# A change to a kernel

A Trainium2 kernel in raw Bass. Each change is traced through the code before it is run; then its result is given, and at the end why.

## The inputs

The reference program's inputs, by name, type and shape:

~~~text
x: float32 [4, 512, 128]
ctx_1024: float32 [4, 154, 128]
mask_Bx1xSxS2_ik1: int32 [4, 1, 512, 154]
L0_attn_Wk: float32 [128, 128]
L0_attn_Wq: float32 [128, 128]
L0_attn_Wv: float32 [128, 128]
L0_xattn_wq: float32 [128, 128]
L0_xattn_bq: float32 [128]
L0_xattn_wk: float32 [128, 128]
L0_xattn_bk: float32 [128]
L0_xattn_wv: float32 [128, 128]
L0_xattn_bv: float32 [128]
L0_xattn_wo: float32 [128, 128]
L0_xattn_bo: float32 [128]
L0_ffn_Wq: float32 [128, 128]
L0_ffn_bq: float32 [128]
L0_ffn_Wk: float32 [128, 128]
L0_ffn_bk: float32 [128]
L0_ffn_Wv: float32 [128, 128]
L0_ffn_bv: float32 [128]
L0_ffn_Wo: float32 [128, 128]
L0_ffn_bo: float32 [128]
L0_ffn_Wg: float32 [128, 8]
L0_ffn_bg: float32 [8]
L0_ffn_W1: float32 [8, 128, 512]
L0_ffn_b1: float32 [8, 512]
L0_ffn_W2: float32 [8, 512, 128]
L0_ffn_b2: float32 [8, 128]
L0_ffn_g1: float32 [128]
L0_ffn_be1: float32 [128]
L0_ffn_g2: float32 [128]
L0_ffn_be2: float32 [128]
~~~

## The kernel

This version passes the check below. Parts that the changes do not touch are left out, as marked.

~~~python
from contextlib import ExitStack
import numpy as np
import concourse.bass as bass
from concourse import mybir
F32 = mybir.dt.float32
F32R = mybir.dt.float32r
BF16 = mybir.dt.bfloat16
I32 = mybir.dt.int32
ALU = mybir.AluOpType
ACT = mybir.ActivationFunctionType
AX = mybir.AxisListType
P = 128
B = 4
# ... lines 14 to 39 left out
    for which, slots in enumerate(((1, 2), (3,), (1, 3), (2,))):
# ... lines 41 to 72 left out
class Own:
    def __init__(self, eng, sem):
        self.eng, self.sem, self.n = eng, sem, 0
    def inc(self, ins):
        self.n += 1
        return ins.then_inc(self.sem, 1)
    def wait(self):
        if self.n:
            self.eng.wait_ge(self.sem, self.n)
# ... lines 82 to 95 left out
NT = (2 * S + NE * (P - 1)) // P
YG = 4
NG = -(-NT // YG)
# ... lines 99 to 105 left out
PLACES_BEHIND = (1, YG + 1, 2 * YG + 1)
OUT_AFTER = 12
# ... lines 108 to 140 left out
def gap_groups(label):
    return [i // YG for i in gap_downs(label) if i % YG == YG - 1 or i == NT - 1]
# ... lines 143 to 156 left out
def w_loads(n):
    return sum(w_slot(m) == w_slot(n) for m in range(n + 1))
# ... lines 159 to 162 left out
def b2_loads(n):
    return sum(min(YG, NT - YG * (m % NG)) for m in range(n % 2, n + 1, 2))
TILES_BEFORE_F = gap_tiles("o3").stop
GROUPS_BEFORE_F = TILES_BEFORE_F // YG
assert GROUPS_BEFORE_F * YG == TILES_BEFORE_F
# ... lines 168 to 171 left out
def build(nc, x, ctx_in, mask, w, consts, experts_in, xs_dram, ys_dram, row_dram, yt_dram, out):
    stack = ExitStack()
    with stack:
        def sb(name, shape, dt=F32):
            return stack.enter_context(nc.sbuf_tensor(name, shape, dt))
        def sem(name):
            return stack.enter_context(nc.semaphore(name))
# ... lines 179 to 202 left out
        b2r = sb("b2r", [P, 2 * YG, D])
# ... lines 204 to 233 left out
        pxt = sb("pxt", [P, 2, S])
        kTa, qTa = pxt[:, 0], pxt[:, 1]
        khi = sb("khi", [P, S], F32R)
        klo = sb("klo", [P, S], F32R)
        qhi = sb("qhi", [P, S], F32R)
        qlo = sb("qlo", [P, S], F32R)
        kst = sb("kst", [P, G, S], F32R)
        qst = sb("qst", [P, G, S], F32R)
        q2st = sb("q2st", [P, G, S], F32R)
        nm = sb("nm", [P, T, G, P], F32R)
        px = sb("px", [P, 2, HG, S])
        pa, pTa = px[:, 0], px[:, 1]
        rope_t, rope_f = px[:, 0], px[:, 1, 0:2]
        ot = sb("ot", [P, G, S])
        sel = ot[:].rearrange("p w (g q) -> p w g q", g=G)
        rs = sb("rs", [P, T, H])
        on = sb("on", [P, T, D])
        onT = sb("onT", [P, S])
        x2 = sb("x2", [P, T, D])
        x2b = sb("x2b", [P, 2, T, D])
        vf = sb("vf", [P, T, H, BLK])
        xn = sb("xn", [P, 2, T, D])
        x1T = sb("x1T", [P, S])
        gt = sb("gt", [P, 10, T, NE])
        gs = sb("gs", [P, 9, T])
        gw = sb("gw", [P, 2, 2, T])
        marks = sb("marks", [P, T * NE], BF16)
        count = sb("count", [P, NE])
        over = sb("over", [P, NE, T])
        ntiles = sb("ntiles", [P, NE])
        below = sb("below", [P, NE, NE])
        first = sb("first", [P, NE])
        reached = sb("reached", [P, NT, NE - 1])
        eid_f = sb("eid_f", [P, NT])
        eid = sb("eid", [P, 2, NT], I32)
        place = sb("place", [P, T, NE])
        placed = sb("placed", [P, 2, T, NE])
        slot_f = sb("slot_f", [P, 2 * T])
        slot_at = sb("slot_at", [P, NG, 2 * T])
        slot = sb("slot", [P, 2, 2 * T], I32)
        row_ids = sb("row_ids", [P, 2 * T], I32)
        row_of = sb("row_of", [P, NT], I32)
        slot_parts = sb("slot_parts", [P, 2, 2 * T], I32)
        noted = sb("noted", [P, 2 * T], I32)
        xs = sb("xs", [P, NT, D])
        xT = sb("xT", [P, NT * P])
        hT = sb("hT", [P, 2, S])
        rep, rot = hT[:, 0, 0:P], hT[:, 0, P:2 * P]
        tri, rows = hT[:, 0, 2 * P:3 * P], hT[0:NROWS, 0, 3 * P:]
        lt = hT[:, 1, 0:P]
        slot_no = px[:, 0, 0]
        placing = (kst, qst, q2st, kst)
        ysb = xs[:, 0:2 * YG, :].rearrange("p (i j) d -> p i j d", i=2)
        yg = sb("yg", [P, 2, T, D])
        outb = yg[:, 1]
        banks = stack.enter_context(nc.psum_tensor("banks", [P, 8, 512], F32))
        bank = [banks[:, i, :] for i in range(8)]
        k = {name: sem(name) for name in (
            "front_loaded", "early_loaded", "sel_loaded", "loaded", "casts", "zeroed", "rows_turned", "bias_cols", "rot_cols", "setup_done",
            "x_loaded", "ctx_loaded", "mask_loaded", "xs_zeroed",
            "ln_var0", "ln_var1", "ln_var2", "ln_var3", "ln_var4",
            "ln_rstd0", "ln_rstd1", "ln_rstd2", "ln_rstd3", "ln_rstd4",
            "ln_hat0", "ln_hat1", "ln_hat2", "ln_hat3",
            "ln_turned0", "ln_turned1", "ln_turned2", "ln_turned3", "ln_T0", "ln_T1", "ln_T2", "ln_T3",
            "a_kq", "a_vp", "a_k", "a_q", "a_v", "a_scores", "a_max", "a_probs", "a_turned", "a_probsT", "a_out",
            "a_done", "xab_ready",
            "c_turned", "ctxT_ready", "mb_ready", "m_turned", "mT_ready", "x_kv", "x_khi", "x_klo", "x_v",
            "x_kst_mm", "x_ktail", "x_kbd_act", "x_kbd_dve", "x_qproj", "x_qhi", "x_qlo", "x_qst_mm", "x_qst",
            "x_s1", "x_max", "x_q2_mm", "x_q2_act", "x_q2_dve", "x_s2", "x_exp", "x_st", "x_expt", "x_av", "x_ot",
            "o_turned", "on_ready", "on_turned", "onT_ready", "o_proj", "x2b_ready", "hat3b_ready",
            "f_proj", "f_vp", "f_rope", "f_full", "f_hi", "f_lo", "f_v", "f_st_mm", "f_qst0", "f_st", "f_s1", "f_max",
            "f_q2_mm", "f_q2", "f_s2", "f_exp", "f_av", "f_ot", "f_ot3",
            "g_logits", "g_biased", "g_shift", "g_exp", "g_marks", "g_ranks", "g_eid", "g_slots",
            "xs_sent", "xs_turned", "xT_ready", "h_ready", "h_act", "y_part", "y_out", "x1_scaled", "x1_ready",
            "y_mixed", "end_hat", "end_scaled",
            "slots_loaded", "xn_hi", "xn_lo", "placing_ready",
            "g_noted", "out_ready", "out_stored", "dve_own",
        )}
        xs_in = [sem(f"xs_in{i}") for i in range(NG)]
        w_in = [sem(f"w_in{i}") for i in range(WSLOTS + WMORE)]
# ... lines 314 to 319 stand in the diff
        def blk(hh):
            return slice(BLK * hh, BLK * (hh + 1))
        A_BANKS = (1, 1, 2, 0)
        XQ_BANKS = (1, 2, 4, 5)
        XQ2_BANKS = (4, 5, 2, 3)
        X_SUM_BANKS = (3, 3, 3, 0)
        X_HEAD_BANKS = (4, 1, 2, 3)
        def weights(n, first, last):
            i = w_slot(n)
            if i < WSLOTS:
                return wp[:, i, first:last]
            first, last = [S + WP * (i - WSLOTS) + c for c in (first, last)]
            return px[:].rearrange("p i h s -> p (i h s)")[:, first:last]
        def a_scores(t):
            first = P if t == 1 else 0
            return bank[A_BANKS[t]][:, first:first + (t + 1) * P]
        def diagonal(hh):
            return kbd[blk(hh), :, hh, :].rearrange("p (b g) k -> p b g k", b=2)
        def key_stacks(hh, first):
            return banks[blk(hh), first:first + 2, 0:2 * KC].rearrange("p b (g k) -> p b g k", g=2)
        @block.sync
        def _(sp):
            front_loads = [
                (eye[:], consts["eye"]), (tri, consts["tri"]), (misc[:], consts["misc"]),
                (wa[:, 0, :], w["L0_attn_Wk"]), (wa[:, 1, :], w["L0_attn_Wq"]), (wa[:, 2, :], w["L0_attn_Wv"]),
            ]
            early_loads = [(rot, consts["rot"]), (wx[:, 1, :], w["L0_xattn_wk"]), (wx[:, 2, :], w["L0_xattn_wv"]),
                           (vecs[:, VEC_XBV, :], w["L0_xattn_bv"].partition_broadcast(P))]
            for r, n in ((ROW_XBQ, "L0_xattn_bq"), (ROW_XBK, "L0_xattn_bk"), (ROW_FBQ, "L0_ffn_bq"),
                         (ROW_FBK, "L0_ffn_bk"), (ROW_G1, "L0_ffn_g1"), (ROW_BE1, "L0_ffn_be1")):
                early_loads.append((rows[r:r + 1, :], w[n].rearrange("(a d) -> a d", a=1)))
            sel_loads = [(sel, consts["sel"].rearrange("w p g q -> p w g q")), (wx[:, 0, :], w["L0_xattn_wq"]),
                         (rep, consts["rep"])]
            assert (len(early_loads), len(sel_loads)) == (N_EARLY_LOADS, N_SEL_LOADS)
            loads = [
                (lt, consts["lt"]), (cos[:], consts["cos"]), (sin[:], consts["sin"]),
                (wx[:, 3, :], w["L0_xattn_wo"]),
                (wf[:, 0, :], w["L0_ffn_Wq"]), (wf[:, 1, :], w["L0_ffn_Wk"]),
                (wf[:, 2, :], w["L0_ffn_Wv"]), (wf[:, 3, :], w["L0_ffn_Wo"]),
                (wg[:], w["L0_ffn_Wg"]), (row_ids[:], consts["row_ids"]),
            ]
            for v, n in ((VEC_XBO, "L0_xattn_bo"), (VEC_FBV, "L0_ffn_bv"),
                         (VEC_FBO, "L0_ffn_bo"), (VEC_G2, "L0_ffn_g2"), (VEC_BE2, "L0_ffn_be2"),
                         (VEC_G1, "L0_ffn_g1"), (VEC_BE1, "L0_ffn_be1")):
                loads.append((vecs[:, v, :], w[n].partition_broadcast(P)))
            loads.append((bg[:], w["L0_ffn_bg"].partition_broadcast(P)))
            def load_x(b):
                sp.dma_start(xin[:], x[b].rearrange("(t p) d -> p t d", p=P)).then_inc(k["x_loaded"], 16)
            def load_ctx(b):
                sp.dma_start(ctx[:, 0, :], ctx_in[b, 0:P, :]).then_inc(k["ctx_loaded"], 16)
                sp.dma_start(ctx[0:KT0, 1, :], ctx_in[b, P:KC, :]).then_inc(k["ctx_loaded"], 16)
            def load_mask(b):
                sp.dma_start(msk[:], mask[b, 0].rearrange("(t p) k -> p t k", p=P)).then_inc(k["mask_loaded"], 16)
            def load_batch(b):
                if b < B:
                    sp.wait_ge(k["a_done"], b)
                    load_x(b)
                    sp.wait_ge(k["c_turned"], b)
                    load_ctx(b)
                    sp.wait_ge(k["mb_ready"], b)
                    load_mask(b)
            def load_expert(p, i):
                n = NT * p + i
                if w_free(n):
                    sp.wait_ge(k["y_part"], w_free(n))
                if n >= W_AHEAD and p < B - 1:
                    sp.wait_ge(w_in[(n - W_AHEAD) % WSLOTS], 16 * ((n - W_AHEAD) // WSLOTS + 1))
                e = sp.value_load(eid[0:1, p % 2, i:i + 1], min_val=0, max_val=NE - 1)
                sp.dma_start(weights(n, 0, WP),
                             experts_in[bass.DynSlice(e, 1)].rearrange("e p c -> (e p) c")).then_inc(w_in[w_slot(n)], 16)
                g = NG * p + i // YG
                if g >= 2:
                    sp.wait_ge(k["y_out"], g - 1)
                sp.dma_start(b2r[:, YG * (g % 2) + i % YG, :],
                             w["L0_ffn_b2"][bass.DynSlice(e, 1)].rearrange("e d -> (e d)").partition_broadcast(P),
                             ).then_inc(b2_in[g % 2], 16)
            def load_tokens(p, g):
                rows_in = xs_dram[S * g:min(S * (g + 1), NT * P)]
                if p:
                    for i in range(2):
                        sp.wait_ge(y_kept[i], 16 * (NG // 2) * p)
                if g >= 2:
                    sp.wait_ge(xs_in[g - 2], 16 * (p + 1))
                sp.dma_start(xs[:, YG * g:min(YG * (g + 1), NT), :],
                             rows_in.rearrange("(j s) d -> s j d", s=P)).then_inc(xs_in[g], 16)
            def keep_y(p, g):
                n = NG * p + g
                if p >= 2:
                    for t in range(T):
                        sp.wait_ge(y_back[t], 16 * 2 * (p - 1))
                sp.wait_ge(k["y_out"], n + 1)
                rows_out = ys_dram[p % 2][S * g:min(S * (g + 1), NT * P)]
                sp.dma_start(rows_out.rearrange("(j s) d -> s j d", s=P),
                             ysb[:, n % 2, 0:min(YG, NT - YG * g), :]).then_inc(y_kept[n % 2], 16)
            load_x(0)
            for dst, src in front_loads:
                sp.dma_start(dst, src).then_inc(k["front_loaded"], 16)
            load_ctx(0)
            load_mask(0)
            for dst, src in early_loads:
                sp.dma_start(dst, src).then_inc(k["early_loaded"], 16)
            for dst, src in sel_loads:
                sp.dma_start(dst, src).then_inc(k["sel_loaded"], 16)
            for dst, src in loads:
                sp.dma_start(dst, src).then_inc(k["loaded"], 16)
            sp.wait_ge(k["zeroed"], 3)
            sp.dma_start(xs_dram.rearrange("(p a) d -> p (a d)", p=P),
                         nm[:].bitcast(F32).rearrange("p t g q -> p (t g q)")[:, 0:NT * P]).then_inc(k["xs_zeroed"], 16)
            sp.dma_start(row_dram.rearrange("(p a) o -> p (a o)", p=P), consts["no_row"]).then_inc(k["xs_zeroed"], 16)
            load_batch(1)
            load_batch(2)
            for p in range(B):
                if p < B - 1:
                    sp.wait_ge(k["g_eid"], p + 1)
                    for i in range(2):
                        load_expert(p, i)
                if p < B - 1:
                    sp.wait_ge(k["xs_sent"], 16 * 2 * T * (p + 1))
                    for g in range(NG):
                        load_tokens(p, g)
                    for i in range(2, WSLOTS):
                        load_expert(p, i)
                ahead = WSLOTS if p < B - 1 else WSLOTS + WMORE
                for i in range(ahead, NT):
                    load_expert(p, i)
                    done = i - ahead + 1
                    if done % YG == 0 and p < B - 1:
                        keep_y(p, done // YG - 1)
# ... lines 448 to 454 stand in the diff
                if p == B - 2:
                    sp.wait_ge(k["g_eid"], B)
                    for i in range(YG):
                        load_expert(B - 1, i)
                    keep_y(p, NG - 2)
                    for i in range(YG, WSLOTS + WMORE):
                        load_expert(B - 1, i)
                    keep_y(p, NG - 1)
                    sp.wait_ge(k["xs_sent"], 16 * 2 * T * B)
                    sp.dma_start(row_of[:], row_dram.rearrange("(s i) o -> s (i o)", s=P)).then_inc(k["slots_loaded"], 16)
                elif p < B - 1:
                    for g in range((NT - ahead) // YG, NG):
# ... lines 467 to 473 stand in the diff
            for i in range(2):
                sp.wait_ge(k["out_ready"], B - 1 + 2 * (i + 1))
                sp.dma_start(out[B - 1].rearrange("(t p) d -> p t d", p=P)[:, 2 * i:2 * i + 2, :],
                             outb[:, 2 * i:2 * i + 2, :]).then_inc(k["out_stored"], 16)
            sp.wait_ge(k["out_stored"], 16 * (B + 1))
        @block.gpsimd
        def _(pool):
            for tile in (kbd, ktail, nm):
                pool.memset(tile[:].bitcast(F32), 0.0).then_inc(k["zeroed"], 1)
            pool.wait_ge(k["front_loaded"], 16 * N_FRONT_LOADS)
            pool.wait_ge(k["ln_var0"], 1)
            pool.tensor_tensor(rstd[:, 0, :], ve[:, 0, :], exponent, ALU.pow).then_inc(k["ln_rstd0"], 1)
            for tile in (vx, vxt, vf):
                pool.memset(tile[:], 0.0).then_inc(k["zeroed"], 1)
            pool.memset(mTt[:], 0.0).then_inc(k["zeroed"], 1)
            pool.memset(euler[:], float(np.e)).then_inc(k["zeroed"], 1)
            pool.memset(ones_b[:], 1.0).then_inc(k["zeroed"], 1)
            pool.wait_ge(k["zeroed"], 9)
            pool.memset(vx[:, :, DH:DH + 1], 1.0).then_inc(k["zeroed"], 1)
            pool.memset(vf[:, :, :, DH:DH + 1], 1.0).then_inc(k["zeroed"], 1)
            def rstd_of(n, b):
                pool.wait_ge(k[f"ln_var{n}"], b + 1)
                pool.tensor_tensor(rstd[:, n, :], ve[:, n, :], exponent, ALU.pow).then_inc(k[f"ln_rstd{n}"], 1)
            def tail(p):
                n = p + 1
                if n < B:
                    rstd_of(1, n)
                    pool.tensor_tensor(xab[:], xa[:], bc(VEC_XBO), ALU.add).then_inc(k["xab_ready"], 1)
                if p >= 0:
                    rstd_of(3, p)
            def send_tokens(p):
                pool.wait_ge(k["g_slots"], p + 1)
                pool.wait_ge(k["ln_hat3"], T * (p + 1))
                if p:
                    for g in range(NG):
                        pool.wait_ge(xs_in[g], 16 * p)
                else:
                    pool.wait_ge(k["xs_zeroed"], 32)
                for j in range(2 * T):
                    pool.indirect_dma_start(xs_dram, bass.IndirectOffsetOnAxis(slot[:, p % 2, j:j + 1], 0),
                                            xn[:, p % 2, j % T, :], None).then_inc(k["xs_sent"], 16)
            def fetch_tokens(p):
                for i in range(2):
                    pool.wait_ge(y_kept[i], 16 * (NG // 2) * (p + 1))
                if p:
                    pool.wait_ge(k["out_stored"], 16 * p)
                for t in range(T):
                    for j in range(2):
                        at = slot[:, p % 2, T * j + t:T * j + t + 1]
                        pool.indirect_dma_start(yg[:, j, t, :], None, ys_dram[p % 2],
                                                bass.IndirectOffsetOnAxis(at, 0)).then_inc(y_back[t], 16)
            def send_ids():
                pool.wait_ge(k["g_noted"], 1)
                pool.wait_ge(k["xs_zeroed"], 32)
                for j in range(2 * T):
                    pool.indirect_dma_start(row_dram, bass.IndirectOffsetOnAxis(noted[:, j:j + 1], 0),
                                            row_ids[:, j:j + 1], None).then_inc(k["xs_sent"], 16)
            def send_rows(i):
                g = i // YG
                n = NG * (B - 1) + g
                if i == 0:
                    pool.wait_ge(k["slots_loaded"], 32)
# ... lines 536 to 542 stand in the diff
                else:
                    pool.wait_ge(k["xn_hi"], 1)
                    pool.wait_ge(k["xn_lo"], 1)
                pool.wait_ge(k["ln_turned3"], p + 1)
                pool.tensor_tensor(xn[:, p % 2], xn[:, p % 2], bc(VEC_G1), ALU.mult).then_inc(k["x1_scaled"], 1)
                pool.wait_ge(k["x1_scaled"], p + 1)
                pool.tensor_tensor(xn[:, p % 2], xn[:, p % 2], bc(VEC_BE1), ALU.add).then_inc(k["x1_ready"], 1)
            def gate_exp(p):
                pool.wait_ge(k["g_shift"], p + 1)
                pool.tensor_tensor(gs[:, 6, :], euler[:], gs[:, 5, :], ALU.pow).then_inc(k["g_exp"], 1)
            def end(p):
                pool.wait_ge(k["end_hat"], T * (p + 1))
                pool.tensor_tensor(outb, outb, bc(VEC_G2), ALU.mult).then_inc(k["end_scaled"], 1)
                pool.wait_ge(k["end_scaled"], p + 1)
                pool.tensor_tensor(outb, outb, x2b[:, p % 2], ALU.add).then_inc(k["out_ready"], 1)
            def finish(p):
                rstd_of(4, p)
                end(p)
            def cross(n):
                p = n - 1
                if p >= 0:
                    gate_exp(p)
                    send_tokens(p)
                if n + 1 < B:
                    rstd_of(0, n + 1)
                rstd_of(2, n)
                pool.wait_ge(k["ln_turned2"], n + 1)
                pool.tensor_tensor(hat3[:], hat3[:], bc(VEC_FBO), ALU.add).then_inc(k["hat3b_ready"], 1)
                if p >= 0:
                    affine_rows(p)
                if p >= 1:
                    fetch_tokens(p - 1)
                    finish(p - 1)
                    pool.wait_ge(k["out_ready"], p)
                pool.tensor_tensor(x2b[:, n % 2], x2[:], bc(VEC_BE2), ALU.add).then_inc(k["x2b_ready"], 1)
            def opening():
                rstd_of(1, 0)
                pool.wait_ge(k["loaded"], 16 * N_LOADS)
                pool.wait_ge(k["ln_hat1"], T)
                pool.tensor_tensor(xab[:], xa[:], bc(VEC_XBO), ALU.add).then_inc(k["xab_ready"], 1)
            opening()
            for n in range(B):
                cross(n)
                tail(n)
            gate_exp(B - 1)
# ... lines 588 to 595 stand in the diff
        def _(act):
            def gelus(p, label):
                if p < 0:
                    return
                for i in label if p == B - 1 else gap_tiles(label):
                    n = NT * p + i
                    act.wait_ge(k["h_ready"], n + 1)
                    if n >= 2:
                        act.wait_ge(k["y_part"], n - 1)
                    for c in range(FC):
                        ins = act.activation(hT[:, n % 2, c * P:(c + 1) * P], bank[h_bank(p, i)][:, c * P:(c + 1) * P], ACT.Gelu,
                                             bias=weights(n, 2 * FF + c, 2 * FF + c + 1))
                    ins.then_inc(k["h_act"], 1)
            def tokens_turned(p, groups=range(NG)):
                for g in groups:
                    act.wait_ge(k["xs_turned"], NG * p + g + 1)
                    width = min(S, NT * P - S * g)
                    turned = bank[(TURN_BANKS if p < B - 1 else PLACE_BANKS)[g]]
                    act.activation(xT[:, S * g:S * g + width], turned[:, 0:width], ACT.Identity,
                                   bias=cols[:, ROW_BE1:ROW_BE1 + 1], scale=cols[:, ROW_G1:ROW_G1 + 1]).then_inc(k["xT_ready"], 1)
            def a_exps(n):
                if n:
                    act.wait_ge(k["f_av"], T * G * n - 1)
                for t in range(T):
                    act.wait_ge(k["a_max"], T * n + max(t, 1) + 1)
                    width = (t + 1) * P
                    act.activation(pa[:, t, 0:width], a_scores(t), ACT.Exp, bias=nmas[:, t:t + 1],
                                   scale=SCALE_A, accum_out=rsa[:, t:t + 1]).then_inc(k["a_probs"], 1)
            def a_probs_turned(n):
                if n:
                    act.wait_ge(k["f_av"], T * G * n)
                for t in range(T):
                    act.wait_ge(k["a_turned"], T * n + max(t, 1) + 1)
                    act.activation(pTa[:, t, 0:(t + 1) * P], a_scores(t), ACT.Copy).then_inc(k["a_probsT"], 1)
            def context_copies(n, ctx_bank, mask_bank):
                act.wait_ge(k["c_turned"], n + 1)
                act.activation(ctxT[:], bank[ctx_bank][:, 0:KC], ACT.Copy).then_inc(k["ctxT_ready"], 1)
                act.wait_ge(k["m_turned"], n + 1)
                turned = bank[mask_bank].bitcast(BF16)
                act.activation(mT[:], turned[:, 0:S], ACT.Copy).then_inc(k["mT_ready"], 1)
                act.activation(mTt[0:KT0, :], turned[0:KT0, S:2 * S], ACT.Copy).then_inc(k["mT_ready"], 1)
            def keys_high(n, i):
                act.wait_ge(k["x_kv"], n + 1)
                act.activation(khi[:, 0:KC], bank[i][:, 0:KC], ACT.Identity,
                               bias=cols[:, ROW_XBK:ROW_XBK + 1]).then_inc(k["x_khi"], 1)
            def key_diagonals(n, first):
                act.wait_ge(k["x_kst_mm"], n + 1)
                for hh in (0, 2):
                    act.activation(diagonal(hh), key_stacks(hh, first), ACT.Identity,
                                   bias=ones_row[blk(hh), :]).then_inc(k["x_kbd_act"], 1)
            def queries_high(n):
                act.wait_ge(k["x_qproj"], n + 1)
                act.activation(qhi[:], bank[0], ACT.Identity, bias=cols[:, ROW_XBQ:ROW_XBQ + 1]).then_inc(k["x_qhi"], 1)
            def copy_x_stacks(n):
                for g in (0, 2):
                    act.wait_ge(k["x_qst_mm"], G * n + g + 1)
                    act.activation(qst[:, g, :], bank[XQ_BANKS[g]], ACT.Copy).then_inc(k["x_qst"], 1)
            def tail(p):
                n = p + 1
                after, ahead = p >= 0, n < B
                if ahead:
                    a_exps(n)
                    a_probs_turned(n)
                if ahead:
                    gelus(p - 1, "ta")
                if ahead:
                    gelus(p - 1, "tb")
                if after:
                    act.wait_ge(k["on_turned"], 2 * p + 2)
                    act.activation(onT[:], bank[4], ACT.Copy).then_inc(k["onT_ready"], 1)
                if ahead:
                    context_copies(n, 0, 2)
                else:
                    for label in LAST_TAIL:
                        gelus(p - 1, label)
                if ahead:
                    gelus(p - 1, "tc")
                if ahead:
                    keys_high(n, 0)
                    act.wait_ge(k["ln_turned1"], n + 1)
# ... lines 676 to 734 left out
                act.activation(khi[:], rope_f[:, 1, :], ACT.Copy).then_inc(k["f_hi"], 1)
                gelus(p, "w5b")
                gelus(p, "w6")
                act.wait_ge(k["f_st_mm"], 2 * G * n + 2)
                act.activation(kst[:, 0, :], bank[ST_BANKS[1]], ACT.Identity, bias=ones_row).then_inc(k["f_st"], 1)
            def self_attention(b):
                def copy_stacks(g):
                    act.wait_ge(k["f_st_mm"], 2 * (G * b + g) + 1)
                    act.activation(qst[:, g, :], bank[ST_BANKS[2 * g]], ACT.Copy).then_inc(k["f_st"], 1)
                    act.wait_ge(k["f_st_mm"], 2 * (G * b + g) + 2)
                    act.activation(kst[:, g, :], bank[ST_BANKS[2 * g + 1]], ACT.Identity, bias=ones_row).then_inc(k["f_st"], 1)
                def copy_q2(g):
                    act.wait_ge(k["f_q2_mm"], G * b + g + 1)
                    act.activation(q2st[:, g, :], bank[q2_bank(g)], ACT.Copy).then_inc(k["f_q2"], 1)
                gelus(b - 1, "o0")
                gelus(b - 1, "o1")
                copy_stacks(1)
                copy_stacks(2)
                gelus(b - 1, "o2")
                gelus(b - 1, "o3")
                copy_q2(0)
                copy_stacks(3)
                for g in range(G):
                    for c in range(T):
                        for i in range(2):
                            act.wait_ge(k["f_s2"], NEXP * b + (g * T + c) * 2 + i + 1)
                            if g * T + c >= 2:
                                act.wait_ge(k["f_av"], T * G * b + g * T + c - 1)
                            act.activation(px[:, c % 2, 2 * i:2 * i + 2, :], banks[:, 4 + 2 * i:6 + 2 * i, :],
                                           ACT.Exp, scale=SCALE_H).then_inc(k["f_exp"], 1)
                            if c == T - 1 and i == 0 and g + 1 < G:
                                copy_q2(g + 1)
                        if g and c == 0:
                            act.wait_ge(k["f_av"], T * G * b + g * T)
                            act.activation(ot[:, g - 1, :], bank[3], ACT.Copy).then_inc(k["f_ot"], 1)
            opening()
            for n in range(B):
                cross(n)
                self_attention(n)
                tail(n)
            act.wait_ge(k["ln_hat3"], T * B)
            act.activation(khi[:], xn[:, (B - 1) % 2].rearrange("p t d -> p (t d)"), ACT.Copy).then_inc(k["xn_hi"], 1)
            for label in LAST_GAPS:
                gelus(B - 2, label)
            tokens_turned(B - 1, (0,))
            for i in range(NT):
                gelus(B - 1, (i,))
                if i in PLACES_BEHIND:
                    tokens_turned(B - 1, (i // YG + 1,))
        @block.vector
        def _(dve):
            own = Own(dve, k["dve_own"])
            def ln_stats(n, src):
                for t in range(T):
                    own.inc(dve.bn_stats(stats[:, n, t, :], src[:, t, :]))
            def ln_moments(n):
                own.wait()
                own.inc(dve.tensor_tensor(lnw[:, n, 0, :], stats[:, n, :, 1], stats[:, n, :, 4], ALU.add))
                own.inc(dve.tensor_tensor(lnw[:, n, 1, :], stats[:, n, :, 1], stats[:, n, :, 4], ALU.subtract))
                own.inc(dve.tensor_tensor(lnw[:, n, 2, :], stats[:, n, :, 2], stats[:, n, :, 5], ALU.add))
                own.wait()
                own.inc(dve.tensor_tensor(lnw[:, n, 3, :], lnw[:, n, 1, :], lnw[:, n, 1, :], ALU.mult))
                own.inc(dve.tensor_scalar(lnw[:, n, 4, :], lnw[:, n, 2, :], 1.0 / D, EPS, ALU.mult, ALU.add))
                own.inc(dve.tensor_scalar(mean[:, n, :], lnw[:, n, 0, :], 0.5, None, ALU.mult))
                own.wait()
                dve.scalar_tensor_tensor(ve[:, n, :], lnw[:, n, 3, :], 0.25, lnw[:, n, 4, :], ALU.mult,
                                         ALU.add).then_inc(k[f"ln_var{n}"], 1)
            def ln_rows(n, b, src, dst, ready):
                dve.wait_ge(k[f"ln_rstd{n}"], b + 1)
                for t in range(T):
                    dve.tensor_scalar(dst[:, t, :], src[:, t, :], mean[:, n, t:t + 1], rstd[:, n, t:t + 1],
                                      ALU.subtract, ALU.mult).then_inc(ready, 1)
            def add_biases(p, label):
                if p < 0:
                    return
                for g in label if p == B - 1 else gap_groups(label):
                    n = NG * p + g
                    width = min(YG, NT - YG * g)
                    if p == B - 1 and g == NG - 1:
                        width -= 1
# ... lines 815 to 821 stand in the diff
                                      b2r[:, YG * (n % 2):YG * (n % 2) + width, :], ALU.add).then_inc(k["y_out"], 1)
            def add_last_bias():
                n, j = NG * B - 1, (NT - 1) % YG
                dve.wait_ge(k["y_part"], NT * B)
                dve.tensor_tensor(ysb[:, n % 2, j, :], bank[y_bank(B - 1, NG - 2)][:, j * D:(j + 1) * D],
                                  b2r[:, YG * (n % 2) + j, :], ALU.add).then_inc(k["y_out"], 1)
            def normalise_heads(t, b, i, heads_bank):
                dve.wait_ge(k["o_turned"], T * (2 * b + i) + t + 1)
                heads = bank[heads_bank].rearrange("p (h c) -> p h c", c=BLK)
                own.inc(dve.reciprocal(rs[:, t, :].unsqueeze(2), heads[:, :, DH:DH + 1]))
                own.wait()
                dve.tensor_tensor(on[:, t, :].rearrange("p (h d) -> p h d", d=DH), heads[:, :, 0:DH],
                                  rs[:, t, :].unsqueeze(2).to_broadcast([P, H, DH]), ALU.mult).then_inc(k["on_ready"], 1)
            def front_copies(b):
                dve.wait_ge(k["ln_turned0"], b + 1)
                dve.tensor_copy(hatT0[:], bank[0]).then_inc(k["ln_T0"], 1)
                dve.wait_ge(k["a_kq"], 2 * b + 1)
                dve.tensor_copy(kTa, bank[1]).then_inc(k["a_k"], 1)
                dve.wait_ge(k["a_kq"], 2 * b + 2)
                dve.tensor_copy(qTa, bank[2]).then_inc(k["a_q"], 1)
                dve.wait_ge(k["a_vp"], b + 1)
                dve.tensor_copy(va[:].rearrange("p t d -> p (t d)"), bank[0]).then_inc(k["a_v"], 1)
            def front_maxima(b):
                for t in range(T):
                    dve.wait_ge(k["a_scores"], T * b + max(t, 1) + 1)
                    own.inc(dve.tensor_reduce(nma[:, t:t + 1], a_scores(t), AX.X, ALU.max, negate=True))
                    own.wait()
                    dve.tensor_scalar(nmas[:, t:t + 1], nma[:, t:t + 1], SCALE_A, None, ALU.mult).then_inc(k["a_max"], 1)
            def mask_bias(b):
                dve.wait_ge(k["mask_loaded"], 16 * (b + 1))
                dve.tensor_scalar(mb[:], msk[:], 0.0, NEG, ALU.is_equal, ALU.mult).then_inc(k["mb_ready"], 1)
            def causal_sums(n):
                dve.wait_ge(k["a_out"], n + 1)
                for t in range(T):
                    ins = dve.scalar_tensor_tensor(xa[:, t, :], bank[1][:, t * D:(t + 1) * D], ria[:, t:t + 1],
                                                   xin[:, t, :], ALU.mult, ALU.add)
                ins.then_inc(k["a_done"], 1)
            def keys_low(n, i):
                dve.wait_ge(k["x_khi"], n + 1)
                dve.scalar_tensor_tensor(klo[:, 0:KC], bank[i][:, 0:KC], cols[:, ROW_XBK:ROW_XBK + 1],
                                         khi[:, 0:KC], ALU.add, ALU.subtract).then_inc(k["x_klo"], 1)
            def values(n, i):
                dve.tensor_tensor(vx[:, :, 0:DH], bank[i][:, 160:160 + D].rearrange("p (h d) -> p h d", d=DH),
                                  vecs[:, VEC_XBV, :].rearrange("p (h d) -> p h d", d=DH), ALU.add).then_inc(k["x_v"], 1)
                for hh in range(HG):
                    p0 = BLK * hh
                    dve.tensor_tensor(
                        vxt[p0:p0 + KT0, :, p0:p0 + DH],
                        bank[i][p0:p0 + KT0, 288:288 + G * DH].rearrange("p (g d) -> p g d", d=DH),
                        vecs[p0:p0 + KT0, VEC_XBV, :].rearrange("p (g c) -> p g c", g=G)[:, :, hh * DH:(hh + 1) * DH],
                        ALU.add).then_inc(k["x_v"], 1)
            def key_diagonals(n, first):
                dve.wait_ge(k["x_kst_mm"], n + 1)
                for hh in (1, 3):
                    dve.tensor_scalar(diagonal(hh), key_stacks(hh, first), ones_row[blk(hh), :], None,
                                      ALU.add).then_inc(k["x_kbd_dve"], 1)
            def queries_low(n):
                dve.wait_ge(k["x_qhi"], n + 1)
                dve.scalar_tensor_tensor(qlo[:], bank[0], cols[:, ROW_XBQ:ROW_XBQ + 1], qhi[:],
                                         ALU.add, ALU.subtract).then_inc(k["x_qlo"], 1)
            def copy_x_stacks(n):
                for g in (1, 3):
                    dve.wait_ge(k["x_qst_mm"], G * n + g + 1)
                    dve.tensor_copy(qst[:, g, :], bank[XQ_BANKS[g]]).then_inc(k["x_qst"], 1)
            def tail(p):
                n = p + 1
                after, ahead = p >= 0, n < B
                if after:
                    dve.wait_ge(k["f_av"], T * G * (p + 1))
                    dve.tensor_copy(ot[:, G - 1, :], bank[3]).then_inc(k["f_ot3"], 1)
                if ahead:
                    dve.wait_ge(k["a_probs"], T * n + T)
                    own.inc(dve.reciprocal(ria[:], rsa[:]))
                if ahead:
                    add_biases(p - 1, "ta")
                if after:
                    normalise_heads(0, p, 1, 4)
                    normalise_heads(1, p, 1, 3)
                if ahead:
                    own.wait()
# ... lines 902 to 1015 left out
            def end_step(p, i):
                mixed = yg[:, 0]
                if i == 0:
                    dve.wait_ge(k["x1_ready"], p + 1)
                    for t in range(T):
                        if p < B - 1:
                            dve.wait_ge(y_back[t], 16 * 2 * (p + 1))
# ... lines 1023 to 1194 left out
            def place_tokens(g):
                if g == NG - 1:
                    dve.wait_ge(k["xs_turned"], NG * (B - 1) + 1)
# ... lines 1198 to 1212 left out
            for g in range(NG):
# ... lines 1214 to 1250 left out
        def _(pe):
# ... lines 1252 to 1256 left out
            def turn_tokens(p, groups):
                for g in groups:
                    pe.wait_ge(xs_in[g], 16 * (p + 1))
                    if TURN_BANKS[g] == Y_BANKS[0]:
                        pe.wait_ge(k["y_out"], NG * p)
                    if TURN_BANKS[g] in TURN_BANKS[:g]:
                        pe.wait_ge(k["xT_ready"], NG * p + TURN_BANKS.index(TURN_BANKS[g]) + 1)
                    for j in range(min(YG, NT - YG * g)):
                        ins = pe.transpose(bank[TURN_BANKS[g]][:, j * P:(j + 1) * P], xs[:, YG * g + j, :], eye[:])
                    ins.then_inc(k["xs_turned"], 1)
            def up(p, i):
                n = NT * p + i
                if p == B - 1:
                    pe.wait_ge(k["xT_ready"], NG * p + i // YG + 1)
                elif i < 2:
                    pe.wait_ge(k["xT_ready"], NG * p + (2, NG)[i])
# ... lines 1273 to 1279 left out
            def down(p, i):
                n = NT * p + i
                g = i // YG
                if i % YG == 0:
                    pe.wait_ge(k["y_out"], NG * p + g - (y_bank(p, g) != y_bank(p, g - 1)))
                    if y_bank(p, g) == Y_BANKS[1]:
                        pe.wait_ge(k["g_biased"], B)
                if n == NT * B - 1:
                    pe.wait_ge(k["y_out"], NG * p + g)
                pe.wait_ge(k["h_act"], n + 1)
                dst = bank[y_bank(p, g - (n == NT * B - 1))][:, (i % YG) * D:(i % YG + 1) * D]
# ... lines 1291 to 1467 left out
            def cross(n):
# ... lines 1469 to 1548 left out
                if p >= 0:
                    turn_tokens(p, range(1, NG))
# ... lines 1551 to 1575 left out
            def self_attention(b):
# ... lines 1577 to 1641 left out
                if b:
                    pe.wait_ge(k["h_act"], NT * (b - 1) + TILES_BEFORE_F)
                    pe.wait_ge(k["y_out"], NG * (b - 1) + GROUPS_BEFORE_F)
# ... lines 1645 to 1720 left out
            def place_tokens(g):
# ... lines 1722 to 1724 left out
                if PLACE_BANKS[g] in PLACE_BANKS[:g]:
                    pe.wait_ge(k["xT_ready"], NG * (B - 1) + PLACE_BANKS.index(PLACE_BANKS[g]) + 1)
# ... lines 1727 to 1733 left out
            for i in range(NT):
# ... lines 1735 to 1737 left out
                if i in PLACES_BEHIND:
                    place_tokens(i // YG + 1)
# ... lines 1740 to 1773 left out
~~~

## The check

Each version is built for the chip and then run in the instruction-level simulator with its race detector on. The run must end, and the outputs must be finite and agree with the reference within bounds. A version can fail by a data race, a semaphore race, a deadlock, NaN or inf, wrong values, a read of memory that it has not written, or a refusal by the build. The simulator fills memory that was never written with NaN and refuses most reads of bytes that still belong to an earlier tile.

## Change 1, to the kernel above

~~~diff
--- before.py
+++ after.py
@@ -314,6 +314,7 @@
         b2_in = [sem(f"b2_in{i}") for i in range(2)]
         y_kept = [sem(f"y_kept{i}") for i in range(2)]
         y_back = [sem(f"y_back{t}") for t in range(T)]
+        y_sent = [sem(f"y_sent{i}") for i in range(2)]
         block = stack.enter_context(nc.Block())
         def bc(v):
             return vecs[:, v, :].unsqueeze(1).to_broadcast([P, T, D])
@@ -448,7 +449,7 @@
                     if p == B - 2 and i == TILES_BEFORE_F + WSLOTS - 1:
                         sp.wait_ge(k["f_av"], T * G * B)
                         sp.dma_start(slot_no, consts["slots"]).then_inc(k["slots_loaded"], 16)
-                    if p and i == OUT_AFTER:
+                    if p and i == (OUT_AFTER if p < B - 1 else NT - 1):
                         sp.wait_ge(k["out_ready"], p)
                         sp.dma_start(out[p - 1].rearrange("(t p) d -> p t d", p=P), outb).then_inc(k["out_stored"], 16)
                 load_batch(p + 3)
@@ -467,7 +468,7 @@
                         keep_y(p, g)
             sp.wait_ge(k["out_stored"], 16 * (B - 1))
             for i in range(2):
-                sp.wait_ge(y_back[i], 16 * (2 * (B - 1) + sum(min(YG, NT - YG * g) for g in range(i, NG, 2))))
+                sp.wait_ge(y_sent[i], 16 * sum(min(YG, NT - YG * g) for g in range(i, NG, 2)))
             for t in range(T):
                 sp.dma_start(yg[:, :, t, :], yt_dram[0:2 * S].rearrange("(j t p) d -> p j t d", j=2, p=P)[:, :, t, :],
                              ).then_inc(xs_in[t], 16)
@@ -536,7 +537,7 @@
                 if i % YG == 0 or i == NT - 1:
                     pool.wait_ge(k["y_out"], n + 1 + (i == NT - 1))
                 pool.indirect_dma_start(yt_dram, bass.IndirectOffsetOnAxis(row_of[:, i:i + 1], 0),
-                                        ysb[:, n % 2, i % YG, :], None).then_inc(y_back[g % 2], 16)
+                                        ysb[:, n % 2, i % YG, :], None).then_inc(y_sent[g % 2], 16)
             def affine_rows(p):
                 if p < B - 1:
                     pool.wait_ge(k["xs_sent"], 16 * 2 * T * (p + 1))
@@ -588,8 +589,10 @@
             affine_rows(B - 1)
             send_ids()
             fetch_tokens(B - 2)
+            for i in range(YG):
+                send_rows(i)
             finish(B - 2)
-            for i in range(NT):
+            for i in range(YG, NT):
                 send_rows(i)
             rstd_of(4, B - 1)
         @block.scalar
@@ -815,7 +818,7 @@
                     dve.wait_ge(k["y_part"], NT * p + YG * g + width)
                     dve.wait_ge(b2_in[n % 2], 16 * b2_loads(n))
                     if p == B - 1 and g >= 2:
-                        dve.wait_ge(y_back[n % 2], 16 * (2 * p + YG))
+                        dve.wait_ge(y_sent[n % 2], 16 * YG)
                     elif n >= 2:
                         dve.wait_ge(y_kept[n % 2], 16 * (n // 2))
                     dve.tensor_tensor(ysb[:, n % 2, 0:width, :], bank[y_bank(p, g)].rearrange("p (j d) -> p j d", d=D)[:, 0:width, :],
~~~

### Trace

1. The diff in order.
- Two semaphores `y_sent[0..1]` are added.
- SP: for p = B-1 the store of `out[p - 1]` moves from i == 12 to i == NT-1. It touches `outb`, `out_ready` and `out_stored`.
- SP: the final wait uses `y_sent[i]` at 16·(tiles of that parity) instead of `y_back[i]` with the offset 16·2·(B-1).
- GpSimd: `send_rows` increments `y_sent[g % 2]` instead of `y_back[g % 2]`.
- GpSimd: `send_rows(0..YG-1)` moves ahead of `finish(B - 2)`; the remaining tiles follow it.
- DVE: for the last batch and g >= 2, `add_biases` waits on `y_sent[n % 2]` at 16·YG.

2. Sizes. YG = 4. `PLACES_BEHIND` = (1, 5, 9) leads to groups 1, 2, 3, and `placing` has four entries, so NG = 4 and NT lies in 13..16. NE is in a left-out line; NE = 8 would give (1024 + 1016)//128 = 15, with T = 4. NT = 15 is used for the trips below. The counts are formulas in NT, so another value in the range changes only the size of group 3.

3. Room for two semaphores. The printed `k` tuple holds about 132 names, then 4 `xs_in`, the `w_in`, 2 + 2 + 4 others and now 2 more. The Trainium skill's overview gives 256 per NeuronCore. `WSLOTS + WMORE` is left out, but it cannot exceed 12 because the passing code's `i == OUT_AFTER` has to be reached in `range(ahead, NT)`. The total is near 158 of the 256 on the core, of which some are reserved, so allocation likely closes.

4. Totals of `y_sent`. `send_rows(i)` has g = i // 4. Tiles 0..3 and 8..11 add 8·16 = 128 to `y_sent[0]`; tiles 4..7 and 12..14 add 7·16 = 112 to `y_sent[1]`. The SP sum over `range(i, NG, 2)` gives 4+4 and 4+3, hence 128 and 112. Both sides agree, and both zero-based counts fit because no other printed line increments `y_sent`.

5. DVE waits on partial counts. For g = 2, n = 14, the wait is `y_sent[0]` >= 64. Can tiles 8..11 contribute to that 64 in place of one of tiles 0..3? `send_rows(8)` waits `y_out` >= n + 1 = 15, and the fifteenth `y_out` increment is the very `add_biases` that waits, so they cannot. For g = 3, n = 15, `y_sent[1]` >= 64 needs tiles 4..7; `send_rows(12)` waits `y_out` >= 16, again after this add. Each count means all four DMAs in full, as the Trainium skill's DMA page requires when several DMAs share a semaphore.

6. `y_back` after the split. `fetch_tokens(p)` adds 2·16 to each `y_back[t]`, so after p = 2 each stands at 96. `end_step(2, 0)` waits `16 * 2 * (p + 1)` = 96. With the sends moved early, would the old shared semaphore have let a send's increment stand in for an unfinished fetch? It would, on t = 0. The new name removes that: `send_rows` no longer adds to `y_back`. `keep_y(2, ...)` needs 32, which is unchanged.

7. Data of the early sends. `send_rows(0..3)` read `ysb[:, 0, 0..3]`, written by `add_biases` for n = 12 and gated by `y_out` >= 13. The earlier reader of that slot, `keep_y(2, 2)` with n = 10, is awaited by DVE through `y_kept[0]` >= 16·6 (n = 0, 2, 4, 6, 8, 10). The indices `row_of` are gated by `slots_loaded` >= 32. Destination `yt_dram` is apart from `fetch_tokens(2)`, which reads `ys_dram[0]` and writes `yg`. The overwrite of slot 0 by n = 14 waits for the sends (step 5). No new overlap appears.

8. The final reload of `yg`. SP used to wait on `y_back` including fetches; is `fetch_tokens(2)` still ordered before SP writes `yg`? DVE `end_step(2)` waits `y_back[t]` >= 96, its results lead through `end_hat`, `finish(2)` and `out_ready` >= 3 to the store of `out[2]`, and SP waits `out_stored` >= 48 before the reload. That store is also the last reader of `outb`. The chain closes it.

9. The moved store. At p = 3 the condition becomes i == NT-1, which lies in `range(ahead, NT)` since ahead <= 12 < NT. It is issued exactly once, after `load_expert(3, 14)`. The p = 1 and p = 2 stores keep i == 12, so `fetch_tokens(2)` still sees `out_stored` >= 32. `load_expert(3, 14)` has g = 15 and waits `y_out` >= 14, the add for n = 13, plus `y_part` from `w_free`. SP waiting longer for `out_ready` no longer holds back the last experts, and nothing printed needs `out[2]` stored before SP's own end section. The count 16·(B-1) stays right.

10. Does the early block on GpSimd starve its own producer? GpSimd now stops in `send_rows(0)` until `y_out` >= 13 before `rstd_of(4, 2)` and `end(2)`. The thirteenth increment needs `y_part` >= 49, hence tiles 0..3 of the last batch. Their experts are loaded by SP in the `p == B - 2` branch. `load_expert(3, 0..3)` precede `keep_y(2, 2)`, and `fetch_tokens(2)` has already waited for all twelve `keep_y` stores, so those loads were issued. The `row_of` load follows `keep_y(2, 3)` and needs `xs_sent` = 512, supplied by `send_ids()` ahead of the block. SP is therefore not waiting on GpSimd here.

11. PE and ACT. ACT's end section waits `ln_hat3`, `xs_turned`, `h_ready` and `y_part`; `affine_rows(3)`, which reads and rewrites `xn`, comes before the block. The printed waits of PE `up` and `down` are `xT_ready`, `y_out`, `g_biased` and `h_act`. None is a product of `finish(2)`.

12. DVE is the remaining partner. If DVE takes the rows of batch 2's last normalisation, whose `ln_rows` waits `ln_rstd4` >= 3, before `add_biases(3, (0,))`, then DVE waits for GpSimd's `rstd_of(4, 2)` while GpSimd waits for `y_out` 13, a cycle. The code that orders them, after `for g in range(NG):`, is left out, as is most of `end_step`. The printed part of step 0 waits `x1_ready` and `y_back`, both supplied before the block. The passing order only shows that the rows came before `add_biases(3, (2,))`, since that add needed sends issued after `finish(2)`. Group 0 is not decided by a printed line.

13. The other direction closes. If group 0's add comes first, `send_rows(0..3)` finish, `finish(2)` runs, then `send_rows(4)` waits `y_out` >= 14. Group 1's add waits only `y_kept[1]` >= 96, `b2_in` and `y_part`, none from `finish(2)`. Group 2 waits only tiles 0..3, now sent before `finish(2)`. Group 3 needs tiles 4..7, sent after it, and `end(2)` needs DVE's rows; the old order had the rows before group 2, so this closes too.

14. Weighing. Counts, data order, the split semaphore and the moved store all close on printed lines. The riskiest new access is the read of `ysb` ahead of `finish(2)`, closed by `pool.wait_ge(k["y_out"], n + 1 + (i == NT - 1))` and by `y_sent` at 16·YG. The residual risk is a deadlock if the unseen DVE code places the batch-2 rows ahead of group 0's bias add. No printed line shows that order, so the forecast is a pass, with deadlock as the alternative.

Verdict before the run: it passes the check (chance of passing: 73 in 100).

### Result

The version passed the check. It also gave the right result on a Trainium2 chip.

## Why change 1 passed

A near version failed with a semaphore race:

~~~text
SemaphoreRace: DVE (I-4973) waits for semaphore $248 y_back0 >= 96, which can be met by Pool (I-1786) (incremented it to 80), Pool (I-1789) (incremented it to 96) and also by Pool (I-1818) (incremented it to 144), Pool (I-1821) (incremented it to 160): on hardware the wait may pass after either.
~~~

From that version to this one:

~~~diff
--- before.py
+++ after.py
@@ -315,4 +315,5 @@
         y_kept = [sem(f"y_kept{i}") for i in range(2)]
         y_back = [sem(f"y_back{t}") for t in range(T)]
+        y_sent = [sem(f"y_sent{i}") for i in range(2)]
         block = stack.enter_context(nc.Block())
         def bc(v):
@@ -468,5 +469,5 @@
             sp.wait_ge(k["out_stored"], 16 * (B - 1))
             for i in range(2):
-                sp.wait_ge(y_back[i], 16 * (2 * (B - 1) + sum(min(YG, NT - YG * g) for g in range(i, NG, 2))))
+                sp.wait_ge(y_sent[i], 16 * sum(min(YG, NT - YG * g) for g in range(i, NG, 2)))
             for t in range(T):
                 sp.dma_start(yg[:, :, t, :], yt_dram[0:2 * S].rearrange("(j t p) d -> p j t d", j=2, p=P)[:, :, t, :],
@@ -537,5 +538,5 @@
                     pool.wait_ge(k["y_out"], n + 1 + (i == NT - 1))
                 pool.indirect_dma_start(yt_dram, bass.IndirectOffsetOnAxis(row_of[:, i:i + 1], 0),
-                                        ysb[:, n % 2, i % YG, :], None).then_inc(y_back[g % 2], 16)
+                                        ysb[:, n % 2, i % YG, :], None).then_inc(y_sent[g % 2], 16)
             def affine_rows(p):
                 if p < B - 1:
@@ -818,5 +819,5 @@
                     dve.wait_ge(b2_in[n % 2], 16 * b2_loads(n))
                     if p == B - 1 and g >= 2:
-                        dve.wait_ge(y_back[n % 2], 16 * (2 * p + YG))
+                        dve.wait_ge(y_sent[n % 2], 16 * YG)
                     elif n >= 2:
                         dve.wait_ge(y_kept[n % 2], 16 * (n // 2))
~~~

The weakest place is the read of `yg` guarded at step 0 of `end_step` for batch B-2. DVE waits there on `y_back[t]` for `16 * 2 * (p + 1)`, which is 96 at p = 2.

Now `fetch_tokens(B - 2)` is followed at once by `send_rows(0..3)`, so fetches and sends can be in flight together. The line that keeps the wait right is `.then_inc(y_sent[g % 2], 16)`.

In the near version the four sends added to `y_back[0]`, from 96 up to 160. The message names this: `y_back0 >= 96` can be met by Pool's increments to 80 and 96, likely the two fetches for t = 0, and also by those to 144 and 160, likely the last two of the four sends.

The rule comes from the message and from the Trainium skill's DMA page: DMAs in flight on one semaphore can fill each other's count, so the wait may pass before the fetched data has landed.

The passing kernel also shared `y_back`, but `finish(B - 2)` stood before all sends, and its `pool.wait_ge(k["end_hat"], T * (p + 1))` (in `end`, which it calls) held them behind `end_hat`, which DVE likely raises, in lines left out, for rows that it normalises after its `y_back` waits.

The two readers of the send counts moved along: `16 * YG` on DVE, and SP's sum without the `2 * (B - 1)` offset.

The trace in hindsight. Step 6 decided it: it asked whether a send could stand in for an unfinished fetch, answered yes on t = 0 under the shared name, and closed it with the new one. The near version's message confirms that answer.

Step 13 slips: "Group 2 waits only tiles 0..3"; that add also waits `y_part` and `b2_in[0]`. The conclusion is unaffected.

Step 12 rested on the left-out DVE code. The pass settles that there is no deadlock. The near message also bears on the order: if the `y_back` wait came before group 0's add on DVE, sends gated by `y_out` >= 13 could not reach it, so group 0's add comes first.

The other counts recomputed hold: 132 names, 128 and 112, 512, 96.

To carry over. When DMAs that add to a shared semaphore are moved ahead of the wait that kept them behind a reader of that semaphore, check whether their increments can now meet that reader's wait; with a semaphore of their own, restart every count that included the old total.
